# A change to a kernel

A Trainium2 kernel in raw Bass. Each change is traced through the code before it is run; then its result is given, and at the end why.

## The inputs

From the reference program:

~~~python
kernel_name = 'mk_perceiver_d1_seqx_r2_0d6eca'
~~~

The reference program's inputs, by name, type and shape:

~~~text
x: float32 [1, 256, 512]
ctx_1024: float32 [1, 25088, 512]
L0_xattn_Wq: float32 [512, 512]
L0_xattn_bq: float32 [512]
L0_xattn_Wk: float32 [512, 512]
L0_xattn_bk: float32 [512]
L0_xattn_Wv: float32 [512, 512]
L0_xattn_bv: float32 [512]
L0_attn_w_in: float32 [1536, 512]
L0_attn_kernel_offsets: float32 [16, 16]
L0_attn_kernel_amplitudes: float32 [16, 16]
L0_attn_kernel_sharpness: float32 [16, 16]
L0_ffn_Wg: float32 [512, 8]
L0_ffn_W1: float32 [8, 512, 1024]
L0_ffn_W2: float32 [8, 512, 1024]
L0_ffn_W3: float32 [8, 1024, 512]
~~~

## The kernel

This version passes the check below. Parts that the changes do not touch are left out, as marked.

~~~python
import math
from contextlib import ExitStack
import concourse.bass as bass
from concourse import mybir
ALU = mybir.AluOpType
ACT = mybir.ActivationFunctionType
F16 = mybir.dt.float16
F32 = mybir.dt.float32
I32 = mybir.dt.int32
AX = mybir.AxisListType.X
P = 128
D = 512
DT = D // P
T = 256
S = 25088
CH = 512
NCH = S // CH
# ... lines 18 to 44 left out
NR = E - 1
# ... lines 46 to 52 left out
def exists(c, n, count=NCH):
    return not isinstance(c, int) or 0 <= c + n < count
def after(c, n, least=0):
# ... lines 56 to 80 left out
def y_banks(q):
    return (0, 1) if row_tiles(q) == 2 else (2 + SINGLES.index(q) % 2,)
# ... lines 83 to 91 left out
def layer(nc, x, ctxt, wq, wk, wv, bv, cols, w_in_dram, wg, w1, w2, w3, out):
    with ExitStack() as ctx:
# ... lines 94 to 174 left out
        which = sb("which", [P, NR], F32)
# ... lines 176 to 217 left out
        ps_proj, ps_s, ps_o = psum("ps_proj", 4), psum("ps_s", 2), psum("ps_o", 2)
# ... lines 219 to 240 left out
        unit_done, seeded, m5_done, u4_done, c22_done = sem("unit_done"), sem("seeded"), sem("m5_done"), sem("u4_done"), sem("c22_done")
        block_high, block_low = sem("block_high"), sem("block_low")
# ... lines 243 to 271 left out
        M1, M5, M6, M2, M7, M3, M4 = (0, 0, 0), (3, 3, 2), (4, 4, 1), (1, 1, 0), (5, 5, 1), (6, 2, 2), (2, 6, 1)
        def bank(h, role):
            return (0, (1, 2)[h], (2, 1)[h])[role]
        def units_through(g):
            return UNITS * g - 6
# ... lines 277 to 283 left out
        C11, C22, C12, C21 = (0, 0, 0), (None, 1, 1), (2, 0, 1), (1, 1, 0)
# ... lines 285 to 309 left out
        def _(sp):
# ... lines 311 to 331 left out
            def step(c, odd):
                for g in range(NG):
                    if exists(c, 0):
                        turn_p(c, g)
                    if g == 0 and exists(c, 3) and after(c, 0):
# ... lines 337 to 389 left out
        def _(pool):
# ... lines 391 to 424 left out
            def ctx_parts(k, odd, half):
                if half == 0:
                    ctx_sums(k, odd)
                    if after(k, -2):
                        pool.wait_ge(unit_done, units_through(2 * (k - 1)))
# ... lines 430 to 471 left out
            def step(c, odd):
                for h in range(2):
                    if exists(c, 2):
                        ctx_parts(c + 2, odd, h)
                    if exists(c, -1) and h == 0:
                        rescale(c - 1, 1, 1 - odd)
                    if exists(c, 0) and h == 1:
                        rescale(c, 0, odd)
                    if exists(c, 0):
# ... lines 481 to 513 left out
                    pool.wait_ge(piece_low_p, k - 1)
                pool.tensor_scalar(wscaled[:, k % 2, :], wst[:, j % 4, n, :], FW_SCALE, None, ALU.mult).then_inc(scaled_p, 1)
                pool.wait_ge(scaled_p, k + 1)
                pool.wait_ge(piece_high, 3 * j + n + 1)
                pool.tensor_tensor(out=weights(1, j)[:, n, :], in0=wscaled[:, k % 2, :], in1=weights(0, j)[:, n, :],
                                   op=ALU.subtract).then_inc(piece_low_p, 1)
            piece_lows_p(1, 1)
            pool.wait_ge(ln_done, 6)
            pool.tensor_copy(xt_s[0][:, :, :], xn[:, :, :]).then_inc(pool_step, 1)
            pool.wait_ge(pool_step, 7)
            pool.tensor_tensor(out=xt_s[1][:, :, :], in0=xn[:, :, :], in1=xt_s[0][:, :, :], op=ALU.subtract).then_inc(xt_done, 1)
        @block.scalar
        def _(act):
            def root(i):
                act.wait_ge(var_ready, i + 1)
                act.activation(rstd[:, :], rstd[:, :], ACT.Sqrt).then_inc(root_done, 1)
            act.dma_start(cols_sb[:, :], cols).then_inc(small_loaded, 16)
            act.dma_start(bvb[:, :], bv.partition_broadcast(P)).then_inc(small_loaded, 16)
            def ctx_highs(k, odd, half):
                if half == 0:
                    act.wait_ge(ctx_loaded[odd], 8 * k + (16 - 8 * odd))
                    act.activation(ctx_s[odd][0][:, 0:2, :, :].rearrange("p b t k -> p (b t) k"), ctx_f[odd][:, :, 0:QUARTER],
                                   ACT.Copy).then_inc(ctx_high, 1)
                else:
                    act.activation(ctx_s[odd][0][:, 2, :, :], ctx_f[odd][:, 2:4, QUARTER:CH], ACT.Copy).then_inc(ctx_high, 1)
            def sum_highs(k, odd, half):
                act.wait_ge(t_sum, 4 * k - 1 + half)
                act.activation(ctx_s[odd][0][:, 3 + 2 * half:5 + 2 * half, :, :], t_f[:, 2 * half:2 * half + 2, :, :],
                               ACT.Copy).then_inc(t_high, 1)
            def weight_high(m, half):
                w, high = w_f[1 + m], (wk_s, wv_s)[m][0]
                if m:
                    act.wait_ge(wv_loaded, 16)
                else:
                    act.wait_ge(wk_loaded[half], 16)
                if half == 0:
                    act.activation(high[:, 0, :, :], w[:, 0:2, 0:QUARTER], ACT.Copy, scale=W_SCALE).then_inc(w_high, 1)
                    act.activation(a21_s(m, 0), w[:, 0:2, QUARTER:D], ACT.Copy, scale=W_SCALE).then_inc(w_high, 1)
                else:
                    for t in range(2):
                        ins = act.activation(high[:, 1:3, t, :], w[:, 2 + t, :].rearrange("p (i d) -> p i d", i=2), ACT.Copy,
                                             scale=W_SCALE)
                    ins.then_inc(w_high, 1)
            def first_high(half):
                act.wait_ge(ctx_loaded[0] if half else first_loaded, 16)
                for j in range(2):
                    ins = act.activation(ctx_s[0][0][:, PLAIN[half][j], :, :],
                                         ctx_f[0][:, 2 * half:2 * half + 2, j * QUARTER:(j + 1) * QUARTER], ACT.Copy)
                ins.then_inc(ctx_high, 1)
            def plain_highs(h, g):
                act.wait_ge(unit_done, 4 * h + g + 1)
                if h == 0:
                    ins = act.activation(k_s[0][0][:, g, :], ps_proj[:, g, :], ACT.Identity, bias=bk_s[:, g:g + 1])
                else:
                    ins = act.activation(v_s[0][0][:, g, :], ps_proj[:, g, :], ACT.Copy)
                ins.then_inc(block_high, 1)
            def weight_sum_highs(m):
                high = (wk_s, wv_s)[m][0]
                for n in range(2):
                    act.wait_ge(s_sum[m], 3 + n)
                    act.activation(high[:, 3 + 2 * n:5 + 2 * n, :, :], sum_f[m][:, 2 * n:2 * n + 2, :, :], ACT.Copy,
                                   scale=W_SCALE).then_inc(w_high, 1)
# ... lines 576 to 582 stand in the diff
                        ins = act.activation(b[:, t, :], a[:, t, :], ACT.Identity, bias=bk_s[:, 2 + t:3 + t])
                else:
                    ins = act.activation(b, a, ACT.Copy)
# ... lines 586 to 592 stand in the diff
            def block_highs(k, h, which, odd):
                role, i, j = which
                g, ps = 2 * k + h, c22_f[:, :, :] if which == C22 else half_bank(bank(h, role))
# ... lines 596 to 602 stand in the diff
                    for t in range(2):
                        ins = act.activation(out_k(0, odd, i, j)[:, t, :], ps[:, t, :], ACT.Identity, bias=bk_s[:, t:t + 1])
                else:
                    ins = act.activation(out_k(0, odd, i, j), ps, ACT.Copy)
                ins.then_inc(block_high, 1)
            def alphas(c, half):
                n = 2 * c + half
                cols = slice(NB * half, NB * half + NB)
                act.wait_ge(dmax_done, n + 1)
                if after(c, -1):
                    act.wait_ge(scaled, n - 1)
                act.activation(alpha[:, cols], dmax[:, cols], ACT.Exp).then_inc(alpha_done, 1)
            def exps(c, g, odd):
                act.wait_ge(nmax_done, NG * c + g + 1)
                if g % 2 == 0 and after(c, -2):
                    act.wait_ge(scaled, 2 * (c - 2) + g // 2 + 1)
                for b in range(2):
                    for r in range(2):
                        col = NB * (g // 2) + 4 * r + 2 * (g % 2) + b
                        ins = act.activation(prob[:, g % 2, (2 * b + r) * HC:(2 * b + r + 1) * HC],
                                             score_banks(c, g)[:, b, r * HC:(r + 1) * HC], ACT.Exp, bias=nmax[odd][:, col:col + 1],
                                             scale=LOGIT_SCALE, accum_out=lsum[odd][:, col:col + 1])
                ins.then_inc(exp_done, 1)
            def p_highs(c, g):
                act.wait_ge(exp_done, NG * c + g + 1)
                fc, fg = back(c, g, 2)
                if exists(fc, 0):
                    act.wait_ge(turned_p[fg], 32 * fc + 32)
                act.activation(p_s[:, g % 2, 0, :], prob[:, g % 2, :], ACT.Copy, scale=P_SCALE).then_inc(p_high, 1)
            def w_in_highs(i, half):
                act.wait_ge(w_in_loaded[i], 16)
                act.activation(w_in_s[i][0][:, 2 * half:2 * half + 2, :], w_in_f[i][:, 2 * half:2 * half + 2, :], ACT.Copy,
                               scale=FW_SCALE).then_inc(w_in_high[i], 1)
            def step(c, odd):
                for h in range(2):
                    strassen = exists(c, 1) and after(c, 0)
                    if exists(c, h) and after(c, h - 1):
                        block_highs(c + h, 1 - h, C21, odd if h == 0 else 1 - odd)
                    if not after(c, 0):
# ... lines 642 to 662 stand in the diff
                        block_highs(c + 1, h, C11, 1 - odd)
# ... lines 664 to 671 stand in the diff
                            act.dma_start(w_in_f[V][:, :, :], w_in_dram[V]).then_inc(w_in_loaded[V], 16)
                            act.wait_ge(unit_done, units_through(2 * LAST))
                        w_in_highs(K, h)
                    if isinstance(c, int) and c == LOOP_END + 1:
                        act.wait_ge(tisa_arg, h + 1)
                        act.activation(tisa_e[:, h, :], tisa_e[:, h, :], ACT.Exp).then_inc(tisa_exp, 1)
            for half in range(2):
                weight_high(0, half)
                first_high(half)
            root(0)
            act.wait_ge(bias_ready, 1)
            for half in range(2):
                weight_high(1, half)
            cross_steps(act, step)
            act.wait_ge(unit_done, units_through(2 * NCH))
            for i in (Q, V):
                for half in range(2):
                    w_in_highs(i, half)
            root(1)
            def x_highs(i):
                for r in range(2):
                    act.wait_ge(ln_turned, 2 * i + r + 1)
                    act.activation(x_s[0][:, :, r * P:(r + 1) * P], ps_s[:, r, :].rearrange("p (t c) -> p t c", t=DT),
                                   ACT.Copy).then_inc(x_high, 1)
            def kq_highs(e):
                act.wait_ge(kq_done, e + 1)
                act.activation(kq_s[0][:, e, :, :].rearrange("p i c -> p (i c)"), KQ_BANK[e], ACT.Copy,
                               scale=A_SCALE / FW_SCALE).then_inc(kq_high, 1)
            def v2_highs(r):
                act.wait_ge(v2_done, r + 1)
                act.activation(v2_s[0][:, r * D:(r + 1) * D], ps_o[:, r, :], ACT.Copy, scale=A_SCALE / FW_SCALE).then_inc(v2_high, 1)
            def exps2(p):
                if p == 0:
                    act.wait_ge(ones_ready, 1)
                act.wait_ge(max2_done, p + 1)
                if p >= 2:
                    act.wait_ge(exp2_done, p - 1)
                act.activation(nmax2[:, 1, p % 2, :], nmax2[:, 0, p % 2, :], ACT.Identity, bias=shift[:, :]).then_inc(nmax2_done, 1)
                if p >= 2:
                    act.wait_ge(p2_low, p - 1)
                act.wait_ge(nmax2_done, p + 1)
                for j in range(2):
                    for r in range(2):
                        slot = 2 * (p % 2) + j
                        ins = act.activation(prob2[:, slot, r * T:(r + 1) * T], logit[:, slot, r * T:(r + 1) * T], ACT.Exp,
                                             bias=nmax2[:, 1, p % 2, 2 * j + r:2 * j + r + 1])
                ins.then_inc(exp2_done, 1)
            def p2_highs(p):
                act.wait_ge(exp2_done, p + 1)
                if p >= 2:
                    act.wait_ge(turned2[(p - 2) % 4], 32 * ((p - 2) // 4) + 32)
                act.activation(p2_s[:, p % 2, 0, :], prob2[:, 2 * (p % 2):2 * (p % 2) + 2, :].rearrange("p h c -> p (h c)"),
                               ACT.Copy).then_inc(p2_high, 1)
            def piece_highs(j, n):
                if n == 0:
                    act.wait_ge(piece_loaded[j % 4], 48 * (j // 4) + 48)
                if j >= SLOTS:
                    if n < 2:
                        act.wait_ge(hg_done, last_of_piece(j - SLOTS) + 1)
                    else:
                        act.wait_ge(y_done, last_of_piece(j - SLOTS) + 1)
                act.activation(weights(0, j)[:, n, :], wst[:, j % 4, n, :], ACT.Copy, scale=FW_SCALE).then_inc(piece_high, 1)
# ... lines 734 to 790 left out
        def _(dve):
# ... lines 792 to 853 left out
            def plain_lows(h, g):
                dve.wait_ge(block_high, 4 * h + g + 1)
                if h == 0:
                    ins = dve.scalar_tensor_tensor(out=k_s[0][1][:, g, :], in0=ps_proj[:, g, :], scalar=bk_s[:, g:g + 1],
                                                   in1=k_s[0][0][:, g, :], op0=ALU.add, op1=ALU.subtract)
                else:
                    ins = dve.tensor_tensor(v_s[0][1][:, g, :], ps_proj[:, g, :], v_s[0][0][:, g, :], ALU.subtract)
                ins.then_inc(block_low, 1)
            for half in range(2):
                weight_low(0, half)
                first_low(half)
            dve.wait_ge(x_loaded, 16)
            layernorm(stream)
            dve.wait_ge(small_loaded, 32)
            link(dve.tensor_scalar(bk_s[:, :], bk_sb, W_SCALE, None, ALU.mult))
            dve.tensor_tensor(bk_d[:, :], bk_s[:, 0:2], bk_s[:, 2:4], ALU.subtract).then_inc(bias_ready, 1)
            turned(0)
            for half in range(2):
                weight_low(1, half)
            def tisa_args(g):
                if g == 0:
                    dve.wait_ge(rel_ready, 1)
                    dve.scalar_tensor_tensor(out=nabs[:, :], in0=shrp_sb, scalar=-1.0, in1=shrp_sb, op0=ALU.mult, op1=ALU.min)
                    link(dve.tensor_copy(rel[:, :], reli[:, :]))
                d = tisa_e[:, g, :]
                link(dve.tensor_scalar(d, rel[:, :], off_sb[:, g:g + 1], None, ALU.subtract))
                dve.scalar_tensor_tensor(out=d, in0=d, scalar=nabs[:, g:g + 1], in1=d, op0=ALU.mult,
                                         op1=ALU.mult).then_inc(tisa_arg, 1)
                if g == 1:
                    dve.wait_ge(sel_ready, 1)
                    for i in range(2):
                        ins = dve.tensor_scalar(tsel[:, i, :], tsel[:, i, :], amp_sb[:, i:i + 1], None, ALU.mult)
                    ins.then_inc(sel_ready, 1)
            def bias_rows():
                for r in range(2):
                    ins = dve.tensor_tensor(xb[:, r, :], stream[:, r, :], bvb[:, :], ALU.add)
                ins.then_inc(state_ready, 1)
            def tisa_scores():
                dve.wait_ge(tisa_summed, 1)
                dve.tensor_copy(reli[0:H2, :].bitcast(F32), ps_proj[0:H2, 2, :]).then_inc(tisa_out, 1)
            def split_q():
                dve.wait_ge(q_done, 1)
                for t in range(DT):
                    ins = dve.tensor_scalar(q_f[:, t, :], ps_o[:, t // 2, (t % 2) * T:(t % 2 + 1) * T], bq_sb[:, t:t + 1],
                                            Q_SCALE, ALU.add, ALU.mult)
                link(ins)
                link(dve.tensor_copy(q_s[0][:, :, :], q_f[:, :, :]))
                ins = dve.tensor_tensor(q_s[1][:, :, :], q_f[:, :, :], q_s[0][:, :, :], ALU.subtract)
                ins.then_inc(q_ready, 1)
            def by_group(t, g):
                return t[:, NB * (g // 2):NB * (g // 2) + NB].rearrange("p (r u) -> p r u", r=2)[:, :, 2 * (g % 2):2 * (g % 2) + 2]
            def maxima(c, g, odd):
                dve.wait_ge(s_done, NG * c + g + 1)
                dve.tensor_reduce(cmax[:, g % 2, :], score_banks(c, g).rearrange("p b (r k) -> p (b r) k", r=2), AX,
                                  ALU.max).then_inc(cmax_done, 1)
                dve.wait_ge(cmax_done, NG * c + g + 1)
                if g == 0 and after(c, -1):
                    dve.wait_ge(dmax_done, 2 * c - 1)
                if g == 2 and after(c, -1):
                    dve.wait_ge(dmax_done, 2 * c)
                dve.scalar_tensor_tensor(out=by_group(nmax[odd], g), in0=cmax[:, g % 2, :].rearrange("p (b r) -> p r b", b=2),
                                         scalar=-LOGIT_SCALE, in1=by_group(nmax[1 - odd], g), op0=ALU.mult, op1=ALU.min).then_inc(nmax_done, 1)
            def p_lows(c, g):
                dve.wait_ge(p_high, NG * c + g + 1)
                dve.scalar_tensor_tensor(out=p_s[:, g % 2, 1, :], in0=prob[:, g % 2, :], scalar=P_SCALE, in1=p_s[:, g % 2, 0, :],
                                         op0=ALU.mult, op1=ALU.subtract).then_inc(p_low, 1)
# ... lines 920 to 926 stand in the diff
                    for t in range(2):
                        ins = dve.scalar_tensor_tensor(out=out_k(1, odd, i, j)[:, t, :], in0=ps[:, t, :], scalar=bk_s[:, t:t + 1],
                                                       in1=out_k(0, odd, i, j)[:, t, :], op0=ALU.add, op1=ALU.subtract)
                else:
                    ins = dve.tensor_tensor(out_k(1, odd, i, j), ps, out_k(0, odd, i, j), ALU.subtract)
# ... lines 932 to 938 stand in the diff
                        ins = dve.scalar_tensor_tensor(out=c_[:, t, :], in0=b[:, t, :], scalar=bk_d[:, t:t + 1], in1=m5_f[:, t, :],
                                                       op0=ALU.add, op1=ALU.add)
                else:
                    ins = dve.tensor_tensor(c_, b, m5_f[:, :, :], ALU.add)
                ins.then_inc(u4_done, 1)
            def add_c22(k, h):
                g = 2 * k + h
                dve.wait_ge(unit_done, units_through(g) + 5)
                dve.tensor_tensor(c22_f[:, :, :], half_bank(bank(h, 1)), m5_f[:, :, :], ALU.add).then_inc(c22_done, 1)
            def add_o(c, half):
                n = 2 * c + half
                dve.wait_ge(pv_done, NG * c + 2 * half + 2)
                dve.wait_ge(scaled, n + 1)
                acc = o_acc[:, half, :, :, :].rearrange("p u r d -> p (u r d)")
                dve.tensor_tensor(acc, acc, out_bank(c, half), ALU.add).then_inc(added, 1)
            def by_rows(t, half):
                return t[:, :, half * QUARTER:(half + 1) * QUARTER]
            def last_base(half):
                cols = slice(NB * half, NB * half + NB)
                dve.wait_ge(scaled, 2 * LAST + half + 1)
                dve.wait_ge(added, 2 * LAST - 1 + half)
                link(dve.reciprocal(l_acc[:, cols], l_acc[:, cols]))
                acc3 = o_acc[:, half, :, :, :].rearrange("p r u d -> p (r u) d")
                link(dve.tensor_tensor(acc3, acc3, l_acc[:, cols].unsqueeze(2).to_broadcast([P, NB, DK]), ALU.mult))
                link(dve.scalar_tensor_tensor(out=by_rows(stream, half), in0=o_acc[:, half, :, :, :]
                                         .rearrange("p r u d -> p r (u d)"), scalar=1.0 / (P_SCALE * W_SCALE),
                                         in1=by_rows(xb, half), op0=ALU.mult, op1=ALU.add))
            def last_o(half):
                cols = slice(NB * half, NB * half + NB)
                dve.wait_ge(pv_done, NG * LAST + 2 * half + 2)
                acc3 = o_acc[:, half, :, :, :].rearrange("p r u d -> p (r u) d")
                dve.tensor_tensor(acc3, out_bank(LAST, half).rearrange("p (u d) -> p u d", u=NB),
                                  l_acc[:, cols].unsqueeze(2).to_broadcast([P, NB, DK]), ALU.mult).then_inc(added, 1)
                dve.wait_ge(added, 2 * LAST + half + 1)
                link(dve.scalar_tensor_tensor(out=by_rows(stream, half), in0=o_acc[:, half, :, :, :]
                                              .rearrange("p r u d -> p r (u d)"), scalar=1.0 / (P_SCALE * W_SCALE),
                                              in1=by_rows(stream, half), op0=ALU.mult, op1=ALU.add))
                return stats(stream, half)
            def w_in_lows(i, half):
                dve.wait_ge(w_in_high[i], half + 1)
                rows = slice(2 * half, 2 * half + 2)
                dve.scalar_tensor_tensor(out=w_in_s[i][1][:, rows, :], in0=w_in_f[i][:, rows, :], scalar=FW_SCALE,
                                         in1=w_in_s[i][0][:, rows, :], op0=ALU.mult, op1=ALU.subtract).then_inc(w_in_low[i], 1)
            def step(c, odd):
                for h in range(2):
                    strassen = exists(c, 1) and after(c, 0)
                    if exists(c, h) and after(c, h - 1):
                        block_lows(c + h, 1 - h, C21, odd if h == 0 else 1 - odd)
                    if not after(c, 0):
                        for g in range(NG):
                            plain_lows(h, g)
                        if h == 0:
# ... lines 991 to 1000 stand in the diff
                    if exists(c, 0):
# ... lines 1002 to 1013 stand in the diff
                        w_in_lows(K, h)
            def last_step():
                block_lows(LAST, 1, C21, LAST % 2)
                add_o(LAST - 1, 0)
                maxima(LAST, 0, LAST % 2)
                maxima(LAST, 1, LAST % 2)
                tisa_scores()
                p_lows(LAST, 0)
                maxima(LAST, 2, LAST % 2)
                add_o(LAST - 1, 1)
                p_lows(LAST, 1)
                maxima(LAST, 3, LAST % 2)
                last_base(0)
                p_lows(LAST, 2)
                p_lows(LAST, 3)
                last_o(0)
                last_base(1)
                w_in_lows(Q, 0)
                w_in_lows(Q, 1)
                link(last_o(1))
            cross_steps(dve, lambda c, odd: step(c, odd) if not isinstance(c, int) or c < LAST else last_step() if c == LAST else None)
            normalised(stream)
            def x_lows(i):
                for r in range(2):
                    dve.wait_ge(x_high, 2 * i + r - 1)
                    dve.tensor_tensor(x_s[1][:, :, r * P:(r + 1) * P], ps_s[:, r, :].rearrange("p (t c) -> p t c", t=DT),
                                      x_s[0][:, :, r * P:(r + 1) * P], ALU.subtract).then_inc(x_split, 1)
            def kq_lows(e):
                dve.wait_ge(kq_high, e + 1)
                dve.scalar_tensor_tensor(out=kq_s[1][:, e, :, :].rearrange("p i c -> p (i c)"), in0=KQ_BANK[e],
                                         scalar=A_SCALE / FW_SCALE, in1=kq_s[0][:, e, :, :].rearrange("p i c -> p (i c)"),
                                         op0=ALU.mult, op1=ALU.subtract).then_inc(kq_low, 1)
            def v2_lows(r):
                dve.wait_ge(v2_high, r + 1)
                dve.scalar_tensor_tensor(out=v2_s[1][:, r * D:(r + 1) * D], in0=ps_o[:, r, :], scalar=A_SCALE / FW_SCALE,
                                         in1=v2_s[0][:, r * D:(r + 1) * D], op0=ALU.mult, op1=ALU.subtract).then_inc(v2_low, 1)
            def logits(p):
                if p % 2 == 0:
                    dve.wait_ge(tisa_loaded[p // 2], 48)
                    dve.wait_ge(s2_done, p // 2 + 1)
                if p >= 2:
                    dve.wait_ge(exp2_done, p - 1)
                slots = slice(2 * (p % 2), 2 * (p % 2) + 2)
                for j in range(2):
                    h, slot = 2 * p + j, 2 * (p % 2) + j
                    bias = bass.AP(tisa, h * 3 * P + 2 * P - 1, [[H2 * 3 * P, P], [P, 2], [-1, 2 * P]])
                    ins = dve.scalar_tensor_tensor(out=logit[:, slot, :].rearrange("p (r k) -> p r k", r=2),
                                                   in0=ps_proj[:, slot, :].rearrange("p (r k) -> p r k", r=2),
                                                   scalar=float(HD) ** -0.5 / A_SCALE ** 2, in1=bias, op0=ALU.mult, op1=ALU.add)
                ins.then_inc(logit_done, 1)
                dve.wait_ge(logit_done, p + 1)
                dve.tensor_reduce(nmax2[:, 0, p % 2, :], logit[:, slots, :].rearrange("p h (r k) -> p (h r) k", r=2), AX, ALU.max,
                                  negate=True).then_inc(max2_done, 1)
            def attended(half):
                cols = slice(half * QUARTER, (half + 1) * QUARTER)
                dve.wait_ge(pv2_done, 8 * half + 8)
                link(dve.reciprocal(lsum2[:, half, :, :].rearrange("p r h -> p (r h)"), ps_o[:, half, 0:2 * 8]))
                link(dve.tensor_tensor(o_acc[:, half, :, :, :].rearrange("p r u d -> p (r u d)").rearrange("p (g d) -> p g d", d=HD),
                                       ps_s[:, half, :].rearrange("p (g d) -> p g d", d=HD),
                                       lsum2[:, half, :, :].rearrange("p r h -> p (r h)").unsqueeze(2)
                                       .to_broadcast([P, 2 * 8, HD]), ALU.mult))
                link(dve.scalar_tensor_tensor(out=stream[:, :, cols], in0=o_acc[:, half, :, :, :].rearrange("p r u d -> p r (u d)"),
# ... lines 1076 to 1127 left out
            def experts_by_rank():
# ... lines 1129 to 1139 left out
                link(dve.tensor_reduce(which[:, :], spread_e[:, 0, :, :], AX, ALU.add))
                dve.tensor_copy(whichi[:, :], which[:, :]).then_inc(which_ready, 1)
# ... lines 1142 to 1249 left out
        def _(pe):
# ... lines 1251 to 1272 left out
            def unit(k, odd, h, m):
                w, x, role = m
                n = (M1, M5, M6, M2, M7, M3, M4).index(m)
                g, fresh = 2 * k + h, m in (M1, M5)
                if isinstance(k, int) and k == 1 and m in (M5, M7):
                    pe.wait_ge(w_split, 7 + 2 * h + (M5, M7).index(m))
                if h == 0:
                    pe.wait_ge(ctx_low, UNITS * k + n + 1)
                if m == M1:
                    pe.wait_ge(block_low, 4 * g - 3)
                elif m == M5:
                    pe.wait_ge(block_low, 4 * g)
                elif m == M6:
# ... lines 1286 to 1300 left out
                ins.then_inc(unit_done, 1)
            def plain(h, g):
                half, sub = g // 2, g % 2
                if h == 1:
                    pe.wait_ge(w_split, 6)
                    pe.wait_ge(block_low, g + 1)
# ... lines 1307 to 1321 left out
                                lhsT, rhs = w[:, sub * P:(sub + 1) * P], x
                            else:
                                lhsT, rhs = x[:, sub * P:(sub + 1) * P], w
                            ins = pe.matmul(ps_proj[:, g, n * QUARTER:(n + 1) * QUARTER], lhsT, rhs,
                                            start=(n == 0 and t == 0 and i == 0), stop=(n == 1 and t == DT - 1 and i == 2),
                                            skip_group_check=True)
                ins.then_inc(unit_done, 1)
            def scores(c, g, odd):
                last = isinstance(c, int) and c == LAST
                if g == 0:
                    pe.wait_ge(block_low, 8 if isinstance(c, int) and c == 0 else 8 * c + 4)
                if isinstance(c, int) and c == 0 and g == 0:
                    pe.wait_ge(q_ready, 1)
                if last and g == 2:
                    pe.wait_ge(block_low, 8 * LAST + 8)
                elif last and g == 3:
                    pe.wait_ge(exp_done, NG * LAST + 1)
                elif g % 2 == 0 and (g or after(c, -1)):
                    pe.wait_ge(exp_done, NG * c + g)
                for r in range(2):
                    for n, (a, b) in enumerate(THREE):
                        for head in range(2):
                            rows = slice(DK * head, DK * head + DK)
                            ins = pe.matmul(score_banks(c, g)[:, head, r * HC:(r + 1) * HC], q_s[a][rows, g, r * P:(r + 1) * P],
                                            k_s[odd][b][rows, g, r * HC:(r + 1) * HC], start=(n == 0), stop=(n == 2))
                ins.then_inc(s_done, 1)
            def weigh(vc, vg, vodd):
                pe.wait_ge(turned_p[vg], 32 * vc + 32)
                if vg == 0:
                    pe.wait_ge(block_low, 8 * vc + 8)
                if isinstance(vc, int) and vc == LAST and vg == 2:
                    pe.wait_ge(exp_done, NG * LAST + 2)
                elif vg % 2 == 0 and (vg or after(vc, -1)):
                    pe.wait_ge(added, 2 * vc + vg // 2)
                for head in range(2):
                    u = 2 * vg + head
                    for r in range(2):
                        col = r * QUARTER + (u % 4) * DK
                        for i in range(2):
                            tile = 2 * r + i
                            for n, (a, b) in enumerate(THREE):
                                ins = pe.matmul(out_bank(vc, vg // 2)[:, col:col + DK], pt_s[:, vg, a, 4 * head + tile, :],
                                                v_s[vodd][b][:, tile, u * DK:(u + 1) * DK],
                                                start=(i == 0 and n == 0), stop=(i == 1 and n == 2))
                ins.then_inc(pv_done, 1)
            def step(c, odd):
                for h in range(2):
                    if not after(c, 0):
                        for g in range(NG):
                            if h == 0 and g == 2:
                                turn(0)
                            plain(h, g)
                        if h == 0:
                            project_q()
                    def units(*which):
                        for m in which:
                            if exists(c, 1) and after(c, 0):
                                unit(c + 1, 1 - odd, h, m)
                    def weighted(half):
                        vc, vg = back(c, 2 * h + half, PV_LAG)
                        if exists(vc, 0):
                            weigh(vc, vg, odd if 2 * h + half >= PV_LAG else 1 - odd)
# ... lines 1384 to 1392 stand in the diff
                odd = LAST % 2
                scores(LAST, 0, odd)
                scores(LAST, 1, odd)
                scores(LAST, 2, odd)
                tisa_scores()
                weigh(LAST - 1, 2, 1 - odd)
                weigh(LAST - 1, 3, 1 - odd)
                scores(LAST, 3, odd)
                for g in range(NG):
                    weigh(LAST, g, odd)
            cross_steps(pe, lambda c, odd: step(c, odd) if not isinstance(c, int) or c < LAST else last_step() if c == LAST else None)
            def keep_busy(count):
                for _ in range(count):
                    pe.matmul(ps_proj[:, 0, :], w_in_s[K][0][:, 0, 0:P], w_in_s[K][0][:, 1, :], start=True, stop=True)
            pe.wait_ge(w_in_low[K], 2)
            keep_busy(8)
            turn(1)
            keep_busy(5)
            pe.wait_ge(x_split, 2)
            def project_kq(e, parts=(K, Q)):
                if e == 0:
                    pe.wait_ge(w_in_low[K], 2)
                    pe.wait_ge(w_in_low[Q], 2)
                for n, i in enumerate((K, Q)):
                    if i in parts:
                        for t in range(DT):
                            for k, (a, b) in enumerate(THREE):
                                ins = pe.matmul(KQ_BANK[e][:, n * T:(n + 1) * T], w_in_s[i][a][:, t, e * P:(e + 1) * P],
                                                x_s[b][:, t, :], start=(t == 0 and k == 0), stop=(t == DT - 1 and k == 2))
                if Q in parts:
                    ins.then_inc(kq_done, 1)
            def project_v2(r):
                pe.wait_ge(kq_low, r + 1)
                pe.wait_ge(w_in_low[V], 2)
                for t in range(DT):
                    for k, (a, b) in enumerate(THREE):
                        ins = pe.matmul(ps_o[:, r, :], x_s[a][:, t, r * P:(r + 1) * P], w_in_s[V][b][:, t, :],
                                        start=(t == 0 and k == 0), stop=(t == DT - 1 and k == 2))
                ins.then_inc(v2_done, 1)
            def scores2(e):
                pe.wait_ge(kq_low, e + 1)
                if e:
                    pe.wait_ge(logit_done, 2 * e)
                for r in range(2):
                    for n, (a, b) in enumerate(THREE):
                        for j in range(4):
                            rows = slice(HD * j, HD * j + HD)
                            ins = pe.matmul(ps_proj[:, j, r * T:(r + 1) * T], kq_s[a][rows, e, 1, r * P:(r + 1) * P],
                                            kq_s[b][rows, e, 0, :], start=(n == 0), stop=(n == 2))
                ins.then_inc(s2_done, 1)
            def weigh2(p):
                pe.wait_ge(turned2[p % 4], 32 * (p // 4) + 32)
                if p == 0:
                    pe.wait_ge(v2_low, 2)
                    pe.wait_ge(ones_ready, 1)
                if p % 4 == 0:
                    pe.wait_ge(kq_low, 3 + p // 4)
                for j in range(2):
                    g = 2 * p + j
                    for r in range(2):
                        col = 8 * r + g % 8
                        for s in range(2):
# ... lines 1455 to 1540 left out
            def weigh3(n):
# ... lines 1542 to 1546 left out
                units = units_of(n)
                for r in range(row_tiles(q)):
                    for i, u in enumerate(units):
                        for k, (a, b) in enumerate(THREE):
                            col = (r + i) * P
                            ins = pe.matmul(y_out(q, r), hh_s[a][:, n % 4, col:col + P],
                                            weights(b, j)[:, 2, (u % 2) * D:(u % 2 + 1) * D],
                                            start=(n == first_step(q) and i == 0 and k == 0),
                                            stop=(n == first_step(q + 1) - 1 and i == len(units) - 1 and k == 2))
# ... lines 1556 to 1611 left out
~~~

## The check

Each version is built for the chip and then run in the instruction-level simulator with its race detector on. The run must end, and the outputs must be finite and agree with the reference within bounds. A version can fail by a data race, a semaphore race, a deadlock, NaN or inf, wrong values, a read of memory that it has not written, or a refusal by the build. The simulator fills memory that was never written with NaN and refuses most reads of bytes that still belong to an earlier tile. The race detector takes semaphore waits and drains, with what follows from them, as order. Queue order serves between TensorE's matmuls and transposes, except in the row-tile case below; on another engine it does not order a compute instruction's write after an earlier compute instruction's read, whatever the distance. It also counts as data races, when nothing orders them, two engines on one PSUM bank and 32-partition quadrant, reads included; two matmuls from different row tiles of one tiling mode into one bank and quadrant; and two Pool instructions in which different Q7 cores both read or both write the same 16 partitions, the cores being counted from each operand's start partition. A wait on an engine's compute instruction covers its earlier compute instructions. Most reads of SBUF or PSUM bytes last written under another tensor's name are refused, padding included.

## Change 1, to the kernel above

~~~diff
--- before.py
+++ after.py
@@ -576,7 +576,7 @@
             def seed(k, h):
                 g = 2 * k + h
                 act.wait_ge(unit_done, units_through(g) + 1)
-                act.wait_ge(block_low, 4 * g - 1)
+                act.wait_ge(block_low, 4 * g - 2)
                 a, b = half_bank(bank(h, 0)), half_bank(bank(h, 1))
                 if h == 0:
                     for t in range(2):
@@ -586,7 +586,7 @@
                 ins.then_inc(seeded, 1)
             def copy_m5(k, h):
                 g = 2 * k + h
-                act.wait_ge(unit_done, units_through(g) + 2)
+                act.wait_ge(unit_done, units_through(g) + 3)
                 if not isinstance(k, int) or g >= 3:
                     act.wait_ge(c22_done, g - 2)
                 act.activation(m5_f[:, :, :], half_bank(bank(h, 2)), ACT.Copy).then_inc(m5_done, 1)
@@ -596,7 +596,7 @@
                 if which == C22:
                     act.wait_ge(c22_done, g - 1)
                 else:
-                    act.wait_ge(unit_done, units_through(g) + {C11: 4, C12: 6, C21: 7}[which])
+                    act.wait_ge(unit_done, units_through(g) + {C11: 2, C12: 6, C21: 7}[which])
                 if h == 1:
                     ins = act.activation(out_v(0, odd, i, j), ps, ACT.Copy)
                 elif which == C11:
@@ -642,21 +642,22 @@
                         for g in range(NG):
                             plain_highs(h, g)
                         weight_sum_highs(h)
+                    if exists(c, 2):
+                        ctx_highs(c + 2, odd, h)
                     if exists(c, -1) and h == 0:
                         alphas(c - 1, 1)
                     if exists(c, 0) and h == 1:
                         alphas(c, 0)
+                    if exists(c, 2):
+                        sum_highs(c + 2, odd, h)
                     if strassen:
                         seed(c + 1, h)
-                    if exists(c, 2):
-                        ctx_highs(c + 2, odd, h)
+                    if exists(c, 0):
+                        exps(c, 2 * h, odd)
                     if strassen:
                         copy_m5(c + 1, h)
                     if exists(c, 0):
-                        exps(c, 2 * h, odd)
                         p_highs(c, 2 * h)
-                    if exists(c, 2):
-                        sum_highs(c + 2, odd, h)
                     if exists(c, 0):
                         exps(c, 2 * h + 1, odd)
                     if strassen:
@@ -664,8 +665,9 @@
                     if exists(c, 0):
                         p_highs(c, 2 * h + 1)
                     if strassen:
-                        for which in (C22, C12):
-                            block_highs(c + 1, h, which, 1 - odd)
+                        block_highs(c + 1, h, C12, 1 - odd)
+                    if strassen:
+                        block_highs(c + 1, h, C22, 1 - odd)
                     if isinstance(c, int) and c == NCH - 2:
                         if h == 0:
                             act.wait_ge(ctx_low, UNITS * NCH)
@@ -920,7 +922,7 @@
             def block_lows(k, h, which, odd):
                 role, i, j = which
                 g, ps = 2 * k + h, c22_f[:, :, :] if which == C22 else half_bank(bank(h, role))
-                dve.wait_ge(block_high, 4 * g + 1 + (C11, C22, C12, C21).index(which))
+                dve.wait_ge(block_high, 4 * g + 1 + (C11, C12, C22, C21).index(which))
                 if h == 1:
                     ins = dve.tensor_tensor(out_v(1, odd, i, j), ps, out_v(0, odd, i, j), ALU.subtract)
                 elif which == C11:
@@ -932,7 +934,7 @@
                 ins.then_inc(block_low, 1)
             def add_u4(k, h):
                 g, b, c_ = 2 * k + h, half_bank(bank(h, 1)), half_bank(bank(h, 2))
-                dve.wait_ge(unit_done, units_through(g) + 3)
+                dve.wait_ge(unit_done, units_through(g) + 4)
                 dve.wait_ge(m5_done, g - 1)
                 if h == 0:
                     for t in range(2):
@@ -991,10 +993,11 @@
                             split_q()
                             bias_rows()
                         weight_sum_lows(h)
+                    if exists(c, 0):
+                        maxima(c, 2 * h, odd)
                     if exists(c, -1):
                         add_o(c - 1, h)
                     if exists(c, 0):
-                        maxima(c, 2 * h, odd)
                         maxima(c, 2 * h + 1, odd)
                     if strassen:
                         add_u4(c + 1, h)
@@ -1002,12 +1005,14 @@
                         p_lows(c, 2 * h)
                     if strassen:
                         add_c22(c + 1, h)
+                    if strassen:
                         block_lows(c + 1, h, C11, 1 - odd)
                     if exists(c, 0):
                         p_lows(c, 2 * h + 1)
                     if strassen:
-                        for which in (C22, C12):
-                            block_lows(c + 1, h, which, 1 - odd)
+                        block_lows(c + 1, h, C12, 1 - odd)
+                    if strassen:
+                        block_lows(c + 1, h, C22, 1 - odd)
                     if isinstance(c, int) and c == LOOP_END + 1:
                         tisa_args(h)
                     if isinstance(c, int) and c == NCH - 2:
@@ -1384,9 +1389,8 @@
                     if exists(c, 0):
                         scores(c, 2 * h, odd)
                         scores(c, 2 * h + 1, odd)
-                    units(M1, M5, M6)
+                    units(M1, M2, M5, M6)
                     weighted(0)
-                    units(M2)
                     weighted(1)
                     units(M7, M3, M4)
             def last_step():
~~~

### Trace

1. Hunks in order.
- `seed`: its `block_low` threshold goes from 4g-1 to 4g-2. It reads PSUM role 0 and writes role 1.
- `copy_m5`: `unit_done` +2 becomes +3. It reads role 2 and writes `m5_f`.
- `block_highs`: the C11 threshold goes from +4 to +2.
- Scalar `step`: `ctx_highs` and `sum_highs` move ahead of `seed`, and `exps(c, 2h)` moves ahead of `copy_m5`. C12 now precedes C22.
- `block_lows`: the index order becomes C11, C12, C22, C21 (`block_high`).
- `add_u4`: `unit_done` +3 becomes +4.
- Vector `step`: the first `maxima` precedes `add_o`. C12 precedes C22.
- Tensor `step`: units run M1, M2, M5, M6, then `weighted(0)`, `weighted(1)`, M7, M3, M4.

2. Do the `unit_done` counts fit the new order? `units_through(g)` is 7g-6, so g=2 starts at 8, the eight plain units. New completions are M1 9, M2 10, M5 11, M6 12, M7 13, M3 14, M4 15.
- `copy_m5` waits for 11, which is M5. `add_u4` waits for 12, which is M6. C11 waits for 10, which is M2.
- `add_c22` keeps +5 (M7), C12 keeps +6 (M3), and C21 keeps +7 (M4).
- At g=3 the base is 15, and the same offsets hold through the last g. The counts fit.

3. Do the block orders agree? Scalar issues C11, C12, C22, with C21 in the next half step. Vector waits `4 * g + 1 + (C11, C12, C22, C21).index(which)` and issues in that order, so each block meets its own count.
- `seed` for g writes role 1, bank (1,2)[h], which was role 2 of g-1, whose last reader is C12. That is now the second low: 4(g-1)+2 = 4g-2.
- At g=2 the threshold is 6, which is `plain_lows(1, 1)`, the reader of bank 1. At g=3 it is 10, C12 of g=2. Closed by `act.wait_ge(block_low, 4 * g - 2)`.

4. Can M1 or M5 reuse a bank too early? M1 waits for 4g-3, which is C11 of g-1 in bank 0, still the first low. M5 waits for 4g, which is C21 of g-1 in the bank that becomes role 2. Both hold.

5. Does `ctx_highs(c + 2)` overwrite `ctx_s[odd]` while chunk c is still read, now that `seed`'s wait comes later?
- For c of 1 or more, the step opens with `block_highs(c, 1, C21)`, waiting for `units_through(2c+1)+7`, the end of chunk c.
- At c=0 that call is absent, but `plain_highs(1, 3)` had waited for unit 8, the last plain unit.
- At c=-1 the writes go to chunk 1's fresh buffer.
- `sum_highs` follows the same waits, and its data is guarded by `t_sum`. Its producer `ctx_sums` is called at the start of `ctx_parts` half 0; its body is left out, so only that position is known. No race is printed here.

6. Do the moved `exps` and `maxima` block anything?
- `exps(c, 2h)` waits for `nmax_done` 4c+2h+1. Its producer now precedes `add_o`, and its scores precede the units on the tensor queue.
- `add_o(c-1, 1)` gives `added` 2c, which `weigh(c, 0)` needs. It follows only `maxima(c, 2)`, whose scores the tensor queue has already issued. No cycle.
- `prob[:, g % 2, :]` is rewritten only after a `maxima` that stands behind `p_lows` of g-2, which itself waited for `p_high`.

7. Are `m5_f` and `c22_f` safe?
- `copy_m5` waits for `c22_done` g-2, which is `add_c22` of g-1, the last reader.
- Vector's C22 read of g-1 is count 4g-1. M5 of g waits for 4g, and `add_c22` waits for M7 behind M5, so the rewrite is ordered.

8. What does M2 meet in its new place? `M2 = (1, 1, 0)` and `M1 = (0, 0, 0)` share role 0, and `bank(h, 0)` is 0 in both halves. M2 adds into the bank that holds M1.
- `seed` copies M1 from that bank: `a, b = half_bank(bank(h, 0)), half_bank(bank(h, 1))`, then `act.activation(b, a, ACT.Copy)` or the biased form, after `units_through(g) + 1`.
- At g=2, `seed` may start at `unit_done` 9, while M2 brings 10. Which wait holds M2 until `seeded` moves?

9. Printed waits that apply to M2:
- The `w_split` wait names only M5 and M7.
- At h=0 it waits for `ctx_low` 7k+4, which orders operand data and not the seed. The tuple giving n keeps the old order, so that wait is merely stricter than M5's.
- M1's branch waits for `block_low` 4g-3, and M5's for 4g. The chain goes on with `elif m == M6:`, and lines 1286 to 1300 are left out.
- M6 adds onto the seeded role 1, so it is the unit that must wait for `seeded`. Under the old order M5 and M6 preceded M2, so M6's wait also protected M1's sum.
- `units(M1, M2, M5, M6)` takes M2 out from behind it.

10. Does another chain order them? At h=1 M2 has no printed wait at all. M1 and M2 are adjacent on the tensor queue, and scalar still has to reach `seed`. `block_low` 4g-3 precedes M1, so it says nothing about a read after M1. `seed` may also be held by its own `block_low` wait or by `sum_highs`, while M2 is not. No printed line joins the end of the seed read to the start of M2.

11. Consequence: a tensor write and a scalar read meet in bank 0 on all four quadrants. The Trainium skill's PSUM page says such accesses raise a collision and must be guarded per bank and quadrant. If M2 also landed first, the seed would hold M1+M2, and C22, C12 and C21 would be wrong. The unordered pair is met first, at k=1, h=0. A separate M2 branch in the omitted lines could close it; in the old order such a branch would have been redundant.

12. Weighing: the counts, block order, ctx moves and queue waits close. M2's write of bank 0 against the seed's read stays open on the printed lines and recurs for every g. The forecast is a data race in PSUM, with the omitted lines of `unit` as the main uncertainty.

Verdict before the run: it fails with a data race (chance of passing: 27 in 100).

### Result

The version failed with a data race.

~~~text
PsumBankConflict: PSUM bank conflict (core 0): Activation READ(ps_proj) and the earlier PE WRITE(ps_proj) both use PSUM bank 0, partitions 0-31, and nothing orders them: the earlier instruction is PE instruction #264 and engine Activation is only synchronized with PE instructions through #252.
Prior Instruction I-4604 :  PE Matmult out=[dt.float32@ps_proj_set+256:[[2048, 128], [1, 256]]] in=[dt.float16@ctx_s11_set+768:[[3584, 128], [1, 256]], dt.float16@wk_s0_set+896:[[3584, 128], [1, 128]]] start_tensor_calc=False stop_tensor_calc=True tile_size=(128, 128) tile_position=(0, 0)  update:S[unit_done]++1
Current Instruction I-1426 : ACT Activation wait:S[block_low]>=6 out=[dt.float32@ps_proj_set+512:[[2048, 128], [1, 256]]] in=[dt.float32@ps_proj_set:[[2048, 128], [1, 256]], dt.float32@bk_s_set+2:[[4, 128], [1, 1]], 1, 0] func=ActivationFunctionType.Identity 
~~~

## Trying a fix

Steps 8 to 11 found it. Activation I-1426 is `seed(1, 0)` reading bank 0 under `block_low` 6; PE I-4604, instruction #264, is M2's last matmul, while the seed is synchronized only through #252. M2 must itself wait for `seeded` g-1, which keeps the new order.

~~~diff
--- before.py
+++ after.py
@@ -1284,4 +1284,6 @@
                 if h == 0:
                     pe.wait_ge(ctx_low, UNITS * k + n + 1)
+                if m == M2:
+                    pe.wait_ge(seeded, g - 1)
                 if m == M1:
                     pe.wait_ge(block_low, 4 * g - 3)
~~~

The first seed is for g=2 and each call adds one, so `seeded` g-1 ends both bank 0 reads before M2 starts. The seed needs only M1 and earlier Vector reads, and `scores` already stand ahead on the tensor queue, so no printed cycle appears. The risk is `sum_highs`, now ahead of `seed`, whose Pool producer is partly left out; M6 likely had the same wait. A hidden second race remains possible, but a pass is expected. Chance of passing: 84 in 100.

The patched version passed the check.

The pass confirms that `pe.wait_ge(seeded, g - 1)` orders M2 behind the seed without deadlock; it was not run on a chip. The patch cures the fault in the new unit order. It gives up M2 and M5 running beside the seed. "The seed needs only M1 and earlier Vector reads" is false: `ctx_highs`, `alphas` and `sum_highs` stand ahead on the scalar queue. M6's wait was guessed at left-out lines.

## Why change 1 failed

The rule comes from the check: two engines on one PSUM bank and 32-partition quadrant need an order, reads included. Before the change M2 stood behind M6, whose left-out branch likely waits for `seeded`; tensor queue order then covered M2. A chip would be exposed too: the Trainium skill's PSUM page says a TensorE write overlapping a ScalarE read there raises an error and mostly gives wrong read data. This is not run on a chip.

The trace in hindsight. Steps 8 to 10 decided it and hold.

Step 6 is false in "It follows only `maxima(c, 2)`": on the vector queue `add_o(c-1, 1)` also stands behind the whole h=0 half, `add_u4`, `add_c22` and the lows included, and it has its own `pv_done` and `scaled` waits.

Step 9's reading of M6's wait was an inference; the lines are left out. The failing run settles the doubt about a separate M2 wait: none ordered this pair. Step 5 rested partly on the unprinted body of `ctx_sums`; the pass of the patched version supports the moved ctx work, and the block and unit counts as well, under the checker.

To carry over. When a matmul is moved ahead of others, check which waits of those others kept it behind a different engine's read or write in the same PSUM bank and 32-partition quadrant.
